# A change to a kernel

A Trainium2 kernel in raw Bass. Each change is traced through the code before it is run; then its result is given, and at the end why.

## The inputs

From the reference program:

~~~python
kernel_name = 'mk_metaformer_d2_conv_nchw1024_r4_f7f9a3'
~~~

The reference program's inputs, by name, type and shape:

~~~text
x: float32 [32, 256, 14, 14]
L0_conv_c1_centroids: float32 [64, 16, 4]
L0_conv_c1_lut: float32 [64, 16, 64]
L0_conv_c1_invt: float32 []
L0_conv_c2_centroids: float32 [64, 16, 9]
L0_conv_c2_lut: float32 [64, 16, 64]
L0_conv_c2_invt: float32 []
L0_conv_c3_centroids: float32 [16, 16, 4]
L0_conv_c3_lut: float32 [16, 16, 256]
L0_conv_c3_invt: float32 []
L0_conv_bn1_g: float32 [64]
L0_conv_bn1_b: float32 [64]
L0_conv_bn2_g: float32 [64]
L0_conv_bn2_b: float32 [64]
L0_conv_bn3_g: float32 [256]
L0_conv_bn3_b: float32 [256]
L0_ffn_router_w: float32 [32, 256]
L0_ffn_expert_weights: float32 [32, 256, 256]
L1_conv_W1: float32 [8, 16, 256]
L1_conv_b1: float32 [8, 16]
L1_conv_W2: float32 [8, 256, 16]
L1_conv_b2: float32 [8, 256]
L1_conv_Wg: float32 [8, 256]
L1_conv_bg: float32 [8]
L1_ffn_Wm: float32 [256, 256]
L1_ffn_bm: float32 [256]
L1_ffn_expert_emb: float32 [32, 16]
L1_ffn_W1: float32 [16, 32, 128]
L1_ffn_b1: float32 [16, 128]
L1_ffn_W2: float32 [16, 128, 32]
L1_ffn_b2: float32 [16, 32]
L1_ffn_Wo: float32 [256, 256]
L1_ffn_bo: float32 [256]
~~~

## The kernel

This version passes the check below. Parts that the changes do not touch are left out, as marked.

~~~python
from contextlib import ExitStack
import concourse.bass as bass
from concourse import mybir
F32 = mybir.dt.float32
F32R = mybir.dt.float32r
U32 = mybir.dt.uint32
ALU = mybir.AluOpType
ACT = mybir.ActivationFunctionType
AX = mybir.AxisListType
B, C, HH = 32, 256, 14
HW = HH * HH
IMGS = 2
CH = IMGS * HW
T = B // IMGS
SUB = 98
NSUB = CH // SUB
# ... lines 17 to 20 left out
E0 = 32
NH, NE, HD, HID = 8, 16, 32, 128
NEG = -3.0e38
EPS_LN_C, EPS_LN_T = 1e-6, 1e-5
def wait(eng, sem, value):
    if not (isinstance(value, int) and value <= 0):
        eng.wait_ge(sem, value)
def staged(eng, front, back, count=T, slots=1, late=None):
    def step(s, i=0):
        for k in range(slots):
            for lag, part in enumerate((front, back, late)):
                t = s - lag
                if part is not None and (t >= 0 if isinstance(i, int) else True) and t < count:
                    part(k, i * 2 + t, i + t // 2, t % 2)
# ... lines 35 to 46 left out
def build(nc, x, c1T, c2T, c3T, invts, lut1, lut2, lut3, bn1, bn2, bn3, routerT, w_moe,
          se_w1T, se_b1, se_w2T, se_b2, se_wgT, se_bg, wm, bm, emb, w1, b1, w2, b2, wo, bo, out):
    with ExitStack() as ctx:
        def sb(name, shape, dt=F32):
            return ctx.enter_context(nc.sbuf_tensor(name, shape, dt))
        def sem(name):
            return nc.alloc_semaphore(name=name)
# ... lines 54 to 61 left out
        V = sb("V", [128, 2, T, CH])
# ... lines 63 to 66 left out
        xs, vv = xv[:, 0], xv[:, 1]
        sq = sb("sq", [128, 2, CH])
        rs = sb("rs", [128, CH])
# ... lines 70 to 82 left out
        mean_w = sb("mean_w", [128, 128])
        ident = sb("ident", [128, 128])
# ... lines 85 to 108 left out
        eps_t = sb("eps_t", [128, 1])
        ps_ctx = ctx.enter_context(ExitStack())
        psMO = ps_ctx.enter_context(nc.psum_tensor("psMO", [128, 2, 512], F32))
        psN = ps_ctx.enter_context(nc.psum_tensor("psN", [128, 2, 512], F32))
        ps4 = ps_ctx.enter_context(nc.psum_tensor("ps4", [128, 4, 512], F32))
        psM, psO = psMO[:, 0], psMO[:, 1]
# ... lines 115 to 245 left out
        class Centroids:
# ... lines 247 to 259 left out
            def scale(self, eng):
# ... lines 261 to 295 left out
        class Norm:
# ... lines 297 to 300 left out
                    sem(f"{name}_{x}") for x in ("mean", "dev", "sqr", "var", "log", "rstd", "done"))
# ... lines 302 to 309 left out
            def act_square(self, eng, t, d):
                wait(eng, self.dev, t + 1)
                eng.activation(sq[:], d, ACT.Square).then_inc(self.sqr, 1)
            def pe_var(self, eng, t):
                wait(eng, self.sqr, t + 1)
                for h in range(2):
                    m = eng.matmul(self.bank[:, 0:CH], mean_w[:], sq[:, h], start=(h == 0), stop=(h == 1))
                m.then_inc(self.var, 1)
            def act_rstd(self, eng, t):
                wait(eng, self.var, t + 1)
                wait(eng, self.done, t)
                eng.activation(rs[:], self.bank[:, 0:CH], ACT.Ln, bias=self.eps[:, 0:1]).then_inc(self.log, 1)
                wait(eng, self.log, t + 1)
                eng.activation(rs[:], rs[:], ACT.Exp, scale=-0.5).then_inc(self.rstd, 1)
            def dve_norm(self, eng, t, d, dst):
                wait_alone(eng, self.rstd, t + 1)
                return eng.tensor_tensor(dst, d, rs[:].unsqueeze(1).to_broadcast([128, 2, CH]), ALU.mult)
        def bn_coefs(name, halves, P, gb):
            s = sem(f"{name}_bn")
            with nc.Block() as block:
                @block.vector
                def _(eng):
# ... lines 332 to 341 left out
                    eng.tensor_tensor(bnb[0:P, 0:halves], g[:, :, 1], bnt[0:P, 0:halves], ALU.subtract).then_inc(s, 1)
                @block.scalar
                def _(eng):
                    eng.wait_ge(s, 1)
                    eng.activation(bnt[0:P, 0:halves], aggr[0:P, 0:halves, 1], ACT.Ln,
                                   bias=eps_t[0:P, 0:1]).then_inc(s, 1)
                    eng.wait_ge(s, 2)
                    eng.activation(bnt[0:P, 0:halves], bnt[0:P, 0:halves], ACT.Exp, scale=-0.5).then_inc(s, 1)
# ... lines 350 to 353 left out
        def amm8(name, first, KP, which, lut_s, blocks, mask, Y, SR):
            per = 64 // blocks
            with phase() as c2:
                def sb2(n, shape, dt=F32):
                    return c2.enter_context(nc.sbuf_tensor(f"{name}_{n}", shape, dt))
# ... lines 359 to 378 left out
                S = {x: sem(f"{name}_{x}") for x in (
                    "wr", "one", "full", "frow", "xsum", "mean", "dev", "sqr", "sqs", "var", "ln", "rstd", "nrm", "vr", "nsc", "max",
                    "tr", "nmt", "sc", "exp", "z", "lz", "rec", "bc", "mul", "look", "lut", "out", "st")}
                ld = [sem(f"{name}_ld{u}") for u in range(3)]
                def live(c):
                    return 0 <= c < T
                with nc.Block() as block:
                    @block.sync
                    def _(eng):
                        if not first:
                            pad_store(eng, (0,))
                        for t in range(T):
                            if first:
                                if t == 2:
                                    constants_sync(eng)
                                wait(eng, S["dev"], t - 1)
# ... lines 395 to 415 left out
                    def _(eng):
# ... lines 417 to 427 left out
                        for s in range(T):
                            if first:
                                u = s % 2
                                wait(eng, ld[u], (s // 2 + 1) * 32)
                                wait(eng, S["mean"], s)
# ... lines 433 to 435 left out
                                wait(eng, S["sqr"], s + 1)
                                wait(eng, S["var"], s)
                                eng.tensor_tensor(qh[:], sq[:, 0], sq[:, 1], ALU.add).then_inc(S["sqs"], 1)
                                wait(eng, S["rstd"], s + 1)
                                eng.tensor_tensor(V[:, :, s], V[:, :, s], rs[:].unsqueeze(1).to_broadcast([128, 2, CH]),
                                                  ALU.mult).then_inc(S["nrm"], 1)
                                wait(eng, S["nrm"], s + 1)
                                wait(eng, S["nsc"], (s - 1) * NSUB * 2)
                                eng.tensor_copy(vr[:, u], V[:, :, s]).then_inc(S["vr"], 1)
# ... lines 445 to 450 left out
                    def _(eng):
# ... lines 452 to 533 left out
                        for s in range(T + 4):
# ... lines 535 to 539 left out
                            if first and live(n):
                                wait(eng, S["xsum"], n + 1)
                                wait(eng, S["lz"], n - 2)
                                eng.matmul(psM[:, 0:CH], mean_w[:], xh[:], start=True, stop=True).then_inc(S["mean"], 1)
# ... lines 544 to 556 left out
                            if first and live(n):
                                wait(eng, S["sqs"], n + 1)
                                eng.matmul(psM[:, 0:CH], mean_w[:], qh[:], start=True, stop=True).then_inc(S["var"], 1)
# ... lines 560 to 578 left out
                            if live(f):
# ... lines 580 to 582 left out
                                mm.then_inc(S["tr"], 1)
                    @block.vector
                    def _(eng):
                        def negmax(f, sub):
                            if sub == 0:
                                wait(eng, S["tr"], f)
                            for bank in range(2):
# ... lines 590 to 597 left out
                                eng.tensor_reduce(dst, src, AX.X, ALU.max, negate=True).then_inc(S["max"], 1)
                        def weigh(l, r):
# ... lines 600 to 602 left out
                            eng.tensor_tensor(at8[:, js], exs[:, l % 2, js], ps4[:, :, 0:CH], ALU.mult).then_inc(S["mul"], 1)
# ... lines 604 to 622 left out
                        for s in range(T + 5):
# ... lines 624 to 626 left out
                            if first and live(n):
                                wait(eng, S["mean"], n + 1)
                                eng.tensor_tensor(V[:, :, n], xs[:, n % 2], psM[:, 0:CH].unsqueeze(1).to_broadcast([128, 2, CH]),
                                                  ALU.subtract).then_inc(S["dev"], 1)
# ... lines 631 to 645 left out
                    def _(eng):
                        def expo(m, r):
# ... lines 648 to 650 left out
                            eng.activation(exs[:, m % 2, 4 * r:4 * r + 4], ps4[:, :, 0:CH], ACT.Exp).then_inc(S["exp"], 1)
# ... lines 652 to 655 left out
                        for s in range(T + 4):
# ... lines 657 to 659 left out
                            if first and live(n):
                                wait(eng, S["dev"], n + 1)
                                wait(eng, S["sqs"], n)
                                eng.activation(sq[:], V[:, :, n], ACT.Square).then_inc(S["sqr"], 1)
                            if live(l - 1):
# ... lines 665 to 668 left out
                                eng.activation(Y[:, l - 1], psO[:, 0:HALF], ACT.Copy).then_inc(S["out"], 1)
                            if first and live(n):
                                wait(eng, S["var"], n + 1)
                                wait(eng, S["nrm"], n)
                                eng.activation(rs[:], psM[:, 0:CH], ACT.Ln, bias=eps_c[:, 0:1]).then_inc(S["ln"], 1)
                                wait(eng, S["ln"], n + 1)
                                eng.activation(rs[:], rs[:], ACT.Exp, scale=-0.5).then_inc(S["rstd"], 1)
                            if live(m):
                                expo(m, 1)
                            if live(m):
                                wait(eng, S["z"], m + 1)
                                eng.activation(rzb[:], psM[:, 0:CH], ACT.Ln).then_inc(S["lz"], 1)
                            if live(f):
                                wait(eng, S["tr"], f + 1)
# ... lines 683 to 687 left out
                                eng.activation(dst, src, ACT.Copy).then_inc(S["nmt"], 1)
                            if live(m):
                                wait(eng, S["lz"], m + 1)
                                eng.activation(rzb[:], rzb[:], ACT.Exp, scale=-1.0).then_inc(S["rec"], 1)
        def bn_pairs(name, gb):
            s = sem(f"{name}_bn")
            with nc.Block() as block:
                @block.tensor
                def _(eng):
                    eng.wait_ge(s, 1)
                    eng.matmul(psM[:, 0:2], pair_w[:], aggr[:, 0], start=True, stop=True).then_inc(s, 1)
                @block.vector
                def _(eng):
# ... lines 701 to 703 left out
                    eng.tensor_copy(aggr[:, 1], psM[:, 0:2]).then_inc(s, 1)
# ... lines 705 to 712 left out
                    eng.tensor_tensor(bnb[:, 0:1], gb[:, 1:2], bnt[:, 0:1], ALU.subtract).then_inc(s, 1)
                @block.scalar
                def _(eng):
                    eng.wait_ge(s, 4)
                    eng.activation(bnt[:, 1:2], bnt[:, 1:2], ACT.Ln, bias=eps_t[:, 0:1]).then_inc(s, 1)
                    eng.wait_ge(s, 5)
                    eng.activation(bnt[:, 1:2], bnt[:, 1:2], ACT.Exp, scale=-0.5).then_inc(s, 1)
# ... lines 720 to 724 left out
        s_pad0, s_pad, s_padst = sem("s_pad0"), sem("s_pad"), [sem(f"s_padst{q}") for q in range(PQ)]
# ... lines 726 to 737 left out
        def pad_fill(eng):
            for q in range(PQ):
                eng.wait_ge(s_pad0, q + 1)
                for t in range(q * TQ, (q + 1) * TQ):
                    m = eng.activation(ypad[:, t, 1:1 + HH, 1:1 + HH], YA[:, t].rearrange("p (r w) -> p r w", r=HH), ACT.Relu,
                                       bias=bnb[:, 0:1], scale=bns[:, 0:1])
# ... lines 744 to 748 left out
        with phase() as c2:
            def sb2(n, shape, dt=F32):
                return c2.enter_context(nc.sbuf_tensor(f"c_{n}", shape, dt))
# ... lines 752 to 762 left out
            S = {x: sem(f"c_{x}") for x in (
# ... lines 764 to 766 left out
            with nc.Block() as block:
# ... lines 768 to 783 left out
                def _(eng):
                    for s in range(T + 4):
# ... lines 786 to 839 left out
                        if live(f):
# ... lines 841 to 843 left out
                            mm.then_inc(S["tr"], 1)
# ... lines 845 to 853 left out
                def _(eng):
                    def negmax(f, b):
                        wait(eng, S["nsc"], f * 2 + b + 1)
                        if b == 0:
                            wait(eng, S["tr"], f)
# ... lines 859 to 872 left out
                    for s in range(T + 5):
# ... lines 874 to 879 left out
                        if live(l):
                            wait(eng, S["bc"], l + 1)
                            wait(eng, S["lut"], l)
                            eng.tensor_tensor(at4[:], exs[:, l % 2], ps4[:, :, 0:HALF], ALU.mult).then_inc(S["mul"], 1)
# ... lines 884 to 886 left out
                def _(eng):
                    for s in range(T + 4):
                        n, f, m, l = s, s - 1, s - 2, s - 3
                        if live(m):
                            wait(eng, S["sc"], m + 1)
                            wait(eng, S["mul"], m - 1)
                            eng.activation(exs[:, m % 2], ps4[:, :, 0:HALF], ACT.Exp).then_inc(S["exp"], 1)
                        if live(n):
                            wait(eng, S["sc"], n - 2)
                            wait(eng, S["yr"], n - 2)
                            eng.activation(y[:, n % 3], YB[:, n], ACT.Relu, bias=bnb[:, 0:1], scale=bns[:, 0:1]).then_inc(S["y"], 1)
                        if live(l - 1):
                            wait(eng, S["lut"], l)
                            eng.activation(OUT[:, :, l - 1], psMO[:, :, 0:CH], ACT.Copy).then_inc(S["out"], 1)
                        if live(f):
                            wait(eng, S["tr"], f + 1)
                            eng.activation(nmT[:], psN[:, 0, 0:CH], ACT.Copy).then_inc(S["nmt"], 1)
                        if live(m):
                            wait(eng, S["z"], m + 1)
                            eng.activation(rzb[:], psN[:, 1, 0:HALF], ACT.Ln).then_inc(S["lz"], 1)
                            wait(eng, S["lz"], m + 1)
                            eng.activation(rzb[:], rzb[:], ACT.Exp, scale=-1.0).then_inc(S["rec"], 1)
# ... lines 909 to 911 left out
        Q = {k: sem(f"q_{k}") for k in ("w", "wo", "set", "hi", "mm1", "gel", "put", "got", "acc", "rt")}
        q_wst = sem("q_wst")
        q_ex = [sem(f"q_ex{a}") for a in range(2)]
        q_stk = [sem(f"q_stk{a}") for a in range(2)]
        q_wb = [sem(f"q_wb{a}") for a in range(3)]
        q_st = [sem(f"q_st{a}") for a in range(2)]
# ... lines 918 to 927 left out
        def sbd(name, shape, dt=F32):
            return d_ctx.enter_context(nc.sbuf_tensor(name, shape, dt))
# ... lines 930 to 933 left out
        GC = 2
        NGR = T // GC
        GS = GC * NSUB
        XB = 5
        r_ctx = ExitStack()
        def sbr(name, shape, dt=F32):
            return r_ctx.enter_context(nc.sbuf_tensor(name, shape, dt))
        router_s = sbr("router_s", [128, 2, E0])
        before = sbr("before", [SUB, SUB])
        before_r = sbr("before_r", [SUB, SUB], F32R)
        iota_i = sbr("iota_i", [SUB, E0 + TILES + 1], U32)
        rev = sbr("rev", [SUB, E0])
        tiles_f = sbr("tiles_f", [E0, TILES])
        expert_f = sbr("expert_f", [E0, 1])
        xnb = sbr("xnb", [SUB, XB, NSUB, C])
        dl = sbr("dl", [SUB, GS, E0])
        exa = sbr("exa", [SUB, GS, E0])
        am = sbr("am", [SUB, GS, E0])
        sc2 = sbr("sc2", [SUB, GS, E0])
        MK = sbr("MK", [SUB, 2, GS, E0])
        MS = sbr("MS", [SUB, GS, E0], F32R)
        MM = sbr("MM", [SUB, 2, GS, E0])
        mx = sbr("mx", [SUB, 6, GS])
        sl = sbr("sl", [SUB, 2, GS])
        rows_s = sbr("rows_s", [SUB, 2, E0])
        st = sbr("st", [E0, 2, 3])
        col = sbr("col", [E0, 8])
        vec = sbr("vec", [E0, 3])
# ... lines 962 to 971 stand in the diff
        d_sc = [sem(f"d_sc{b}") for b in range(XB)]
        def freed_by(e):
            last = 0
            for h in range(2):
                lo, hi = max(512 * e, T * CH * h), min(512 * e + 512, T * CH * (h + 1))
                if lo < hi:
                    last = max(last, (hi - 1 - T * CH * h) // CH + 1)
            return last
        def of_chunk(t):
            return V[:, :, t]
        with nc.Block() as block:
            @block.sync
            def _(eng):
                eng.dma_start(router_s[:], routerT.rearrange("(h p) e -> p h e", p=128)).then_inc(D["w"], 16)
                todo = sorted(range(E0), key=lambda e: (freed_by(e), e))
                def weights(chunks):
                    while todo and freed_by(todo[0]) <= chunks:
                        e = todo.pop(0)
                        wait(eng, D["pre"], freed_by(e))
                        eng.dma_start(w_moe_s[:, 512 * e:512 * e + 512].rearrange("p (h c) -> p h c", h=2),
                                      w_moe[e].rearrange("(h p) c -> p h c", p=128)).then_inc(D["wm"], 16)
                for t in range(T):
                    wait(eng, D["x1"], t - 1)
                    for h in range(2):
                        eng.dma_start(xs[:, t % 2, h].rearrange("p (b w) -> p b w", b=IMGS), x_v[t, :, h]).then_inc(d_ld[t % 2], 16)
# ... lines 997 to 1000 left out
            def _(eng):
                eng.memset(before[:], 1.0).then_inc(D["set"], 1)
# ... lines 1003 to 1006 left out
                eng.memset(owned[:], 0.0).then_inc(D["set"], 1)
                eng.wait_ge(D["set"], 2)
                eng.affine_select(out=before[:], in_=before[:], compare_op=ALU.is_ge, fill=0.0, base=-1,
                                  pattern=[[1, SUB]], channel_multiplier=-1).then_inc(D["set"], 1)
# ... lines 1011 to 1013 left out
                eng.wait_ge(D["set"], 3)
                eng.tensor_copy(before_r[:], before[:]).then_inc(D["const"], 1)
                eng.wait_ge(s_zf, ZQ * 16)
                for t in range(T):
                    wait(eng, D["slot"], t // GC + 1)
                    wait(eng, D["ev"], 2 * (t + 1))
                    for s in range(NSUB):
                        for j in range(2):
                            eng.indirect_dma_start(
                                xg_d.ap(), bass.IndirectOffsetOnAxis(ap=SLOT[:, t * NSUB + s, j:j + 1], axis=0),
                                xnb[:, t % XB, s], None).then_inc(d_sc[t % XB], 16)
                for b in range(XB):
                    eng.wait_ge(d_sc[b], (T - b + XB - 1) // XB * 16 * NSUB * 2)
            @block.vector
            def _(eng):
                count = [0]
                def step(ins):
                    ins.then_inc(D["chain"], 1)
                    count[0] += 1
                    eng.wait_ge(D["chain"], count[0])
                def many(i):
                    return mx[:, i].unsqueeze(2).to_broadcast([SUB, GS, E0])
                def residual_in(t):
                    for h in range(2):
                        m = eng.scalar_tensor_tensor(out=pre[t % 2][:, h], in0=OUT[:, h, t], scalar=bns[:, h:h + 1],
                                                     in1=V[:, h, t], op0=ALU.mult, op1=ALU.add)
                    m.then_inc(D["pre"], 1)
                def residual(t):
# ... lines 1042 to 1063 stand in the diff
                    step(eng.scalar_tensor_tensor(out=am[:], in0=dl[:], scalar=0.0, in1=revb, op0=ALU.is_equal, op1=ALU.mult))
                    step(eng.tensor_reduce(mx[:, 1], am[:], AX.X, ALU.max))
                    step(eng.tensor_tensor(MK[:, 0], am[:], many(1), ALU.is_equal))
                    step(eng.scalar_tensor_tensor(out=sc2[:], in0=MK[:, 0], scalar=NEG, in1=dl[:], op0=ALU.mult, op1=ALU.add))
                def second_best(g):
                    wait(eng, D["e2"], g)
                    eng.tensor_reduce(mx[:, 2], sc2[:], AX.X, ALU.max).then_inc(D["top"], 1)
                    eng.wait_ge(D["top"], g + 1)
                    step(eng.tensor_tensor(am[:], sc2[:], many(2), ALU.is_equal))
                    step(eng.tensor_tensor(am[:], am[:], revb, ALU.mult))
                    step(eng.tensor_reduce(mx[:, 3], am[:], AX.X, ALU.max))
                    step(eng.tensor_tensor(MK[:, 1], am[:], many(3), ALU.is_equal))
                    wait(eng, D["rank"], g)
                    eng.tensor_tensor(MS[:], MK[:, 0], MK[:, 1], ALU.add).then_inc(D["mask"], 1)
                def grow(g):
                    old, new = st[:, g % 2], st[:, (g + 1) % 2]
                    eng.tensor_tensor(vec[:, 0:1], old[:, 0:1], old[:, 2:3], ALU.add)
                    eng.scalar_tensor_tensor(out=vec[:, 1:2], in0=old[:, 1:2], scalar=float(ROWS), in1=old[:, 2:3],
                                             op0=ALU.mult, op1=ALU.add)
                    wait(eng, D["tot"], g + 1)
                    step(eng.tensor_tensor(new[:, 0:1], old[:, 0:1], tot_ps, ALU.add))
                    step(eng.tensor_scalar(col[:, 0:1], new[:, 0:1], 1.0 / ROWS, (ROWS - 1) / (2.0 * ROWS), ALU.mult, ALU.add))
                    step(eng.tensor_scalar(col[:, 1:2], col[:, 0:1], 8388608.0, None, ALU.add))
                    step(eng.tensor_scalar(new[:, 1:2], col[:, 1:2], -8388608.0, None, ALU.add))
                    step(eng.tensor_tensor(col[:, 2:3], new[:, 1:2], old[:, 1:2], ALU.subtract))
                    eng.tensor_scalar(rhs_n[:], before[0:E0, 0:E0], col[:, 2:3], old[:, 1:2], ALU.mult, ALU.add).then_inc(D["rhsn"], 1)
                def place(g):
# ... lines 1091 to 1095 left out
                    eng.tensor_tensor(rhs_v[:], ident[0:E0, 0:E0].unsqueeze(1).to_broadcast([E0, 3, E0]),
                                      vec[:].unsqueeze(2).to_broadcast([E0, 3, E0]), ALU.mult).then_inc(D["rhsv"], 1)
                    step(eng.tensor_tensor(col[:, 4:5], col[:, 3:4], col[:, 2:3], ALU.add))
                    step(eng.scalar_tensor_tensor(out=col[:, 6:7], in0=col[:, 2:3], scalar=1.0, in1=vec[:, 2:3],
                                                  op0=ALU.min, op1=ALU.mult))
                    step(eng.tensor_tensor(new[:, 2:3], old[:, 2:3], col[:, 6:7], ALU.add))
                def slots(g):
                    pos = psP[0:SUB, 0:GS * E0].rearrange("p (s e) -> p s e", e=E0)
                    def row(i):
                        return rows_s[:, i].unsqueeze(1).to_broadcast([SUB, GS, E0])
                    wait(eng, D["rowv"], g + 1)
                    wait(eng, D["rank"], g + 1)
                    step(eng.tensor_tensor(am[:], pos, row(0), ALU.is_ge))
                    step(eng.tensor_tensor(am[:], am[:], row(1), ALU.mult))
                    step(eng.tensor_tensor(am[:], am[:], pos, ALU.add))
                    step(eng.tensor_tensor(MM[:], MK[:], am[:].unsqueeze(1).to_broadcast([SUB, 2, GS, E0]), ALU.mult))
                    step(eng.tensor_reduce(sl[:], MM[:], AX.X, ALU.add))
                    part = slice(g * GS, (g + 1) * GS)
                    eng.tensor_copy(SLOT[:, part].rearrange("p s j -> p j s"), sl[:]).then_inc(D["slot"], 1)
                def shares(g):
                    part = slice(g * GS, (g + 1) * GS)
                    wait(eng, D["exp"], g + 1)
                    wait(eng, D["e2"], g + 1)
                    step(eng.tensor_reduce(mx[:, 4], exa[:], AX.X, ALU.add))
                    step(eng.reciprocal(P12[:, part, 0], mx[:, 4]))
                    eng.tensor_tensor(P12[:, part, 1], mx[:, 5], P12[:, part, 0], ALU.mult)
                    step(eng.scalar_tensor_tensor(out=owned[:], in0=tiles_f[:], scalar=col[:, 3:4], in1=owned[:],
                                                  op0=ALU.is_lt, op1=ALU.add))
# ... lines 1124 to 1144 stand in the diff
                        shares(g - 1)
                    if not placing and g >= 0:
                        best(g)
                        second_best(g)
                shares(NGR - 1)
                eng.tensor_scalar(owned[:], owned[:], -1.0, float(NGR), ALU.mult, ALU.add).then_inc(D["own"], 1)
                eng.wait_ge(D["eid"], 1)
                eng.tensor_copy(EID[:], psP[0:1, 0:TILES])
            @block.scalar
            def _(eng):
                def relu(t):
                    wait(eng, D["pre"], t + 1)
# ... lines 1157 to 1195 stand in the diff
                        wait(eng, D["top"], g + 1)
# ... lines 1197 to 1230 stand in the diff
                def totals(g):
                    wait(eng, D["mask"], g + 1)
                    wait(eng, D["slot"], g)
                    for k in range(GS):
                        m = eng.matmul(tot_ps, MS[:, k].bitcast(F32), ones_c[0:SUB], start=(k == 0), stop=(k == GS - 1))
                    m.then_inc(D["tot"], 1)
                def next_tile(g):
                    wait(eng, D["rhsn"], g + 1)
                    eng.matmul(nb_ps, rhs_n[:], ones_c[0:E0], start=True, stop=True).then_inc(D["nb"], 1)
                def ranks(g):
                    wait(eng, D["rhsv"], g + 1)
                    eng.matmul(psP[0:SUB, 0:GS * E0], before_r[:], MS[:].rearrange("p s e -> p (s e)"), start=True, stop=False)
                    for k in range(GS - 1):
                        eng.matmul(psP[0:SUB, (k + 1) * E0:GS * E0], ones_r[0:SUB, 0:SUB],
                                   MS[:, k].unsqueeze(1).to_broadcast([SUB, GS - 1 - k, E0]), start=False, stop=False)
                    eng.matmul(psP[0:SUB, 0:GS * E0], ones_f[0:E0, 0:SUB],
                               rhs_v[:, 0].unsqueeze(1).to_broadcast([E0, GS, E0]), start=False, stop=True).then_inc(D["rank"], 1)
# ... lines 1248 to 1255 stand in the diff
                    if 0 <= f < T:
# ... lines 1257 to 1272 stand in the diff
        X = {k: sem(f"x_{k}") for k in ("tr", "ev", "mm", "y")}
        x_ld = [sem(f"x_ld{u}") for u in range(2)]
        x_st = [sem(f"x_st{u}") for u in range(2)]
        PAIRS = TILES // 2
        xr = vv[:].rearrange("p u h c -> p (u h c)")[:, 0:4 * C].rearrange("p (u r c) -> p u r c", u=2, r=2)
        xt = xs[:].rearrange("p u h c -> p (u h c)")[:, 0:4 * C].rearrange("p (u r c) -> p u r c", u=2, r=2)
        yr = [b[:].rearrange("p h c -> p (h c)")[:, 0:2 * C] for b in (ex, sq)]
        with nc.Block() as block:
            @block.sync
            def _(eng):
                def front(k, t, n, u):
                    wait(eng, X["tr"], t - 1)
                    eng.dma_start(xr[:, u], xg_d.ap()[at_chunk(t, 2 * ROWS)].rearrange("(r p) c -> p r c", p=ROWS)).then_inc(x_ld[u], 16)
                staged(eng, front, None, PAIRS, 1)
            @block.tensor
            def _(eng):
                def front(k, t, n, u):
                    wait_alone(eng, x_ld[u], (n + 1) * 16)
                    wait_alone(eng, X["ev"], t - 1)
                    for r in range(2):
                        for h in range(2):
                            m = eng.transpose(psS[:, u, (2 * r + h) * 128:(2 * r + h + 1) * 128],
                                              xr[:, u, r, h * 128:(h + 1) * 128], ident[:])
                    m.then_inc(X["tr"], 1)
                def experts_of(tiles):
                    return nc.values_load_multi_w_load_instructions(
                        EID[:, tiles], [mybir.EngineType.PE], min_val=0, max_val=E0 - 1)[1]
                def back(t, u, experts):
                    wait(eng, X["ev"], t + 1)
                    wait(eng, X["y"], t - 1)
# ... lines 1303 to 1306 left out
                    m.then_inc(X["mm"], 1)
# ... lines 1308 to 1323 left out
            def _(eng):
                def front(k, t, n, u):
                    wait(eng, X["tr"], t + 1)
                    wait(eng, X["mm"], t - 1)
                    eng.activation(xt[:, u].rearrange("p r c -> p (r c)"), psS[:, u], ACT.Copy).then_inc(X["ev"], 1)
                def late(k, t, n, u):
                    wait(eng, X["y"], t + 1)
# ... lines 1331 to 1336 left out
            def _(eng):
                def back(k, t, n, u):
                    wait(eng, X["mm"], t + 1)
                    wait(eng, x_st[u], n * 16)
                    eng.tensor_copy(yr[u], psZ[:, u]).then_inc(X["y"], 1)
# ... lines 1342 to 1348 left out
        def early_tile(i):
            src = rz[:].rearrange("p h c -> p (h c)") if i < 0 else BIG[:, 2 * T * CH + 4 * CH:]
            at_ = max(i, 0) * 512
# ... lines 1352 to 1365 left out
        def route(eng, r, steps):
            L = lambda i: route_tile(r, i)
            S_ = lambda i: rs16[:, i]
            many = lambda i: rs16[:, i].unsqueeze(2).to_broadcast([SUB, NSUB * NH, NE])
# ... lines 1370 to 1413 left out
        def route_store(eng, r, use):
            wait(eng, Q["got"], use + 1)
            for c, at_, off, n in GATE_STORES[r]:
                eng.dma_start(wt_d.ap()[c].rearrange("h e n -> (h e) n")[:, at_:at_ + n], wts[:, off:off + n]).then_inc(q_wst, 16)
        H = {k: sem(f"h_{k}") for k in ("w", "set", "scl", "w0", "y", "tr", "x2", "mean1", "dev1", "sq1", "var1", "log1", "rstd1", "n1",
# ... lines 1419 to 1421 left out
        h_g = [sem(f"h_g{b}") for b in range(GB)]
        f_hst = sem("f_hst")
        f_wst = [sem(f"f_wst{u}") for u in range(2)]
# ... lines 1425 to 1452 left out
        psL, psE = ps4[0:SUB, 2], ps4[:, 3]
# ... lines 1454 to 1461 left out
        with nc.Block() as block:
            @block.sync
            def _(eng):
# ... lines 1465 to 1468 left out
                eng.wait_ge(H["set"], 1)
# ... lines 1470 to 1494 left out
            def _(eng):
                eng.memset(embd[:], 0.0).then_inc(H["set"], 1)
                eng.iota(rev_i[:], pattern=[[-1, NE]], base=NE, channel_multiplier=0).then_inc(Q["set"], 1)
                eng.wait_ge(Q["set"], 1)
                eng.tensor_copy(rev16[:], rev_i[:]).then_inc(Q["set"], 1)
                eng.memset(foldm[:], 0.0).then_inc(Q["set"], 1)
                for r in range(4):
                    eng.wait_ge(Q["set"], r + 3)
                    eng.affine_select(out=foldm[:], in_=foldm[:], compare_op=ALU.not_equal, fill=1.0,
                                      base=-32 * r, pattern=[[-1, HD]], channel_multiplier=1).then_inc(Q["set"], 1)
# ... lines 1505 to 1511 left out
                def split(c):
# ... lines 1513 to 1516 left out
                    eng.tensor_tensor(hs_r[:, 1], hs[:, c % 2], hs_r[:, 0].bitcast(F32), ALU.subtract).then_inc(H["lo"], 1)
# ... lines 1518 to 1524 left out
            def _(eng):
# ... lines 1526 to 1534 left out
                def add_experts(c):
                    wait(eng, H["tr"], c + 1)
                    eng.tensor_tensor(V[:, :, c], V[:, :, c], psN[:, :, 0:CH], ALU.add).then_inc(H["x2"], 1)
                def deviation_1(c):
                    wait(eng, H["mean1"], c + 1)
                    eng.tensor_tensor(OUT[:, :, c], V[:, :, c], both(psM[:, 0:CH]), ALU.subtract).then_inc(H["dev1"], 1)
                def normalise_1(c):
                    wait(eng, H["rstd1"], c + 1)
                    eng.tensor_tensor(OUT[:, :, c], OUT[:, :, c], both(rs[:]), ALU.mult).then_inc(H["n1"], 1)
                    wait(eng, H["n1"], c + 1)
                    eng.tensor_reduce(YS[:, c], OUT[:, :, c].rearrange("p h (b w) -> p h b w", b=IMGS), AX.X, ALU.add).then_inc(H["ys"], 1)
                def gate_max(c):
                    wait(eng, H["gate"], c + 1)
                    eng.tensor_reduce(gs[:, 0:1], gate_ps, AX.X, ALU.max, negate=True).then_inc(H["max"], 1)
# ... lines 1549 to 1569 left out
                def deviation_2(c):
                    wait(eng, H["mean2"], c + 1)
                    wait(eng, H["lin"], c - 1)
                    eng.tensor_tensor(vv[:, c % 2], V[:, :, c], both(psO[:, 0:CH]), ALU.subtract).then_inc(H["dev2"], 1)
                def normalise_2(c):
                    wait(eng, H["rstd2"], c + 1)
                    eng.tensor_tensor(vv[:, c % 2], vv[:, c % 2], both(rs2), ALU.mult).then_inc(H["n2"], 1)
                def choose(c):
                    lgs = psL.rearrange("p (s e) -> p s e", e=NE)
                    wait(eng, H["lgd"], c + 1)
                    eng.tensor_reduce(mxf[:], lgs, AX.X, ALU.max).then_inc(H["mx"], 1)
                    wait(eng, H["mx"], c + 1)
                    wait(eng, H["exp"], c)
                    eng.tensor_tensor(dlf[:], lgs, mxf[:].unsqueeze(2).to_broadcast([SUB, NSUB * NH, NE]),
                                      ALU.subtract).then_inc(H["dl"], 1)
# ... lines 1585 to 1587 left out
                for s in range(1, T + 7):
# ... lines 1589 to 1613 left out
                    if s in (4, 5):
                        eng.wait_ge(Q["hi"], 1)
                        rows = slice(32 if s == 4 else 96, 64 if s == 4 else 128)
                        eng.tensor_tensor(w1_r[rows], w1_s[rows], w1_r[rows].bitcast(F32), ALU.subtract).then_inc(Q["hi"], 1)
                        eng.wait_ge(Q["set"], 2)
# ... lines 1619 to 1624 left out
            def _(eng):
                def weigh_first(c):
                    wait(eng, h_g[c % GB], (c // GB + 1) * 16 * NSUB * 2)
                    wait(eng, H["tr"], c - 1)
# ... lines 1629 to 1631 left out
                def square_1(c):
                    wait(eng, H["dev1"], c + 1)
                    wait(eng, H["var1"], c)
                    eng.activation(sq[:], OUT[:, :, c], ACT.Square).then_inc(H["sq1"], 1)
                def square_2(c):
                    wait(eng, H["dev2"], c + 1)
                    wait(eng, H["var2"], c)
                    eng.activation(sq2[:], vv[:, c % 2], ACT.Square).then_inc(H["sq2"], 1)
                def inverse_1(c):
                    wait(eng, H["var1"], c + 1)
                    wait(eng, H["n1"], c)
                    eng.activation(rs[:], psM[:, 0:CH], ACT.Ln, bias=eps_c[:, 0:1]).then_inc(H["log1"], 1)
                    wait(eng, H["log1"], c + 1)
                    eng.activation(rs[:], rs[:], ACT.Exp, scale=-0.5).then_inc(H["rstd1"], 1)
                def inverse_2(c):
                    wait(eng, H["var2"], c + 1)
                    wait(eng, H["n2"], c)
                    eng.activation(rs2, psO[:, 0:CH], ACT.Ln, bias=eps_t[:, 0:1]).then_inc(H["log2"], 1)
                    wait(eng, H["log2"], c + 1)
                    eng.activation(rs2, rs2, ACT.Exp, scale=-0.5).then_inc(H["rstd2"], 1)
                def heads(c):
                    wait(eng, H["lin"], c + 1)
                    wait(eng, H["lo"], c - 1)
                    wait(eng, H["lgd"], c - 1)
# ... lines 1656 to 1658 left out
                def gate_exp(c):
                    wait(eng, H["max"], c + 1)
                    eng.activation(gate[:, 0], gate_ps, ACT.Exp, bias=gs[:, 0:1], accum_out=gs[:, 1:2]).then_inc(H["gexp"], 1)
                    eng.activation(hid[:], hid_ps, ACT.Relu, bias=b1t[:, 0:1]).then_inc(H["hid"], 1)
                def gate_turned(c):
                    wait(eng, H["gtr"], c + 1)
                    eng.activation(gT[:], gt_ps, ACT.Copy).then_inc(H["gt"], 1)
                def sigmoid_exp(c):
                    wait(eng, H["w2"], c + 1)
                    wait(eng, H["sig"], 2 * c)
                    eng.activation(sg[:], sg_ps.rearrange("p (h b) -> p h b", h=2), ACT.Exp, scale=-1.0).then_inc(H["sgx"], 1)
                def weights_exp(c):
                    wait(eng, H["dl"], c + 1)
                    wait(eng, f_wst[c % 2], c // 2 * 16)
                    eng.activation(exf[:, c % 2], dlf[:], ACT.Exp).then_inc(H["exp"], 1)
# ... lines 1674 to 1696 left out
            def _(eng):
                def turn(c):
                    wait(eng, H["x2"], c)
                    for s in range(NSUB):
                        if s % 2 == 0:
                            wait(eng, H["y"], 2 * c + s // 2 + 1)
                        for h in range(2):
                            m = eng.transpose(psN[:, h, s * SUB:(s + 1) * SUB], yn[:, c % 2, s, h * 128:(h + 1) * 128],
                                              ident[0:SUB, 0:SUB])
                    m.then_inc(H["tr"], 1)
# ... lines 1707 to 1737 left out
                def gate_turn(c):
                    wait(eng, H["div"], 2 * c + 2)
                    wait(eng, H["hid"], c + 1)
                    eng.transpose(gt_ps, gate[:, 1], ident[0:IMGS, 0:IMGS]).then_inc(H["gtr"], 1)
# ... lines 1742 to 1759 left out
                def logits(c):
                    wait(eng, H["hs"], c + 1)
                    wait(eng, H["dl"], c)
                    for s in range(NSUB):
                        for m_ in range(2):
                            dst = psL[:, s * HE + m_ * 64:s * HE + m_ * 64 + 64]
                            m = eng.matmul(dst, hs[:, c % 2, m_, s * SUB:(s + 1) * SUB],
                                           embd[:].rearrange("p a e -> p (a e)"), start=True, stop=True)
                    m.then_inc(H["lgd"], 1)
# ... lines 1769 to 1869 left out
        with nc.Block() as block:
# ... lines 1871 to 1955 left out
            def _(eng):
                eng.preload_act_table_set("gelu_and_others")
                for m in range(4 * NG):
# ... lines 1959 to 1961 left out
                    eng.activation(hid[:, m % 8], psA[m % 3][:], ACT.Gelu,
                                   bias=b1_s[:, m % 16:m % 16 + 1]).then_inc(Q["gel"], 1)
# ... lines 1964 to 2051 left out
~~~

## The check

Each version is built for the chip and then run in the instruction-level simulator with its race detector on. The run must end, and the outputs must be finite and agree with the reference within bounds. A version can fail by a data race, a semaphore race, a deadlock, NaN or inf, wrong values, a read of memory that it has not written, or a refusal by the build. The simulator fills memory that was never written with NaN and refuses most reads of bytes that still belong to an earlier tile.

## Change 1, to the kernel above

~~~diff
--- before.py
+++ after.py
@@ -962,10 +962,17 @@
         rhs_n = sbr("rhs_n", [E0, E0])
         rhs_v = sbr("rhs_v", [E0, 3, E0])
         owned = sbr("owned", [E0, TILES])
+        EM = E0 + 1
+        router_c = sbr("router_c", [128, 2, EM])
+        neg_mean = sbr("neg_mean", [SUB, T, NSUB])
+        sq_sum = sbr("sq_sum", [SUB, T, NSUB])
+        rstd = sbr("rstd", [SUB, T, NSUB])
+        shift = sbr("shift", [SUB, T, NSUB])
         pre = [at[:], rz[:]]
         psL, psP = psN[:, 0], psN[:, 1]
+        psLG = [psL, psM]
         tot_ps, nb_ps, rows_ps = psP[0:E0, 480:481], psP[0:E0, 481:482], psP[0:SUB, 288:288 + 2 * E0]
-        D = {k: sem(f"d_{k}") for k in ("w", "set", "const", "pre", "relu", "x1", "mean", "dev", "sqr", "var", "log", "rstd", "nrm",
+        D = {k: sem(f"d_{k}") for k in ("w", "set", "const", "pre", "relu", "x1", "mean", "sqr", "log", "rstd", "shift", "wmean", "wc",
                                         "tr", "lgd", "ev", "dl", "exp", "top", "e2", "mask", "tot", "rank", "rhsn", "nb", "rhsv", "rows",
                                         "rowv", "slot", "own", "eid", "chain", "wm")}
         d_ld = [sem(f"d_ld{u}") for u in range(2)]
@@ -1042,22 +1049,29 @@
                     wait(eng, d_ld[t % 2], (t // 2 + 1) * 32)
                     wait(eng, D["relu"], t + 1)
                     eng.tensor_tensor(of_chunk(t), xs[:, t % 2], pre[t % 2], ALU.add).then_inc(D["x1"], 1)
-                def deviation(t):
-                    wait(eng, D["mean"], t + 1)
-                    wait(eng, D["lgd"], t - 1)
-                    eng.tensor_tensor(vv[:, t % 2], of_chunk(t), psM[:, 0:CH].unsqueeze(1).to_broadcast([128, 2, CH]),
-                                      ALU.subtract).then_inc(D["dev"], 1)
-                def normalise(t):
-                    wait(eng, D["rstd"], t + 1)
-                    eng.tensor_tensor(vv[:, t % 2], vv[:, t % 2], rs[:].unsqueeze(1).to_broadcast([128, 2, CH]),
-                                      ALU.mult).then_inc(D["nrm"], 1)
+                def centre_router():
+                    eng.wait_ge(D["wmean"], 1)
+                    eng.tensor_tensor(router_c[:, :, 0:E0], router_s[:], psO[:, 0:E0].unsqueeze(1).to_broadcast([128, 2, E0]), ALU.subtract)
+                    eng.tensor_copy(router_c[:, :, E0], mean_w[:, 0:2]).then_inc(D["wc"], 1)
+                def logits(g):
+                    return psLG[g % 2][0:SUB, 0:GS * EM].rearrange("p (s e) -> p s e", e=EM)
+                def means(f):
+                    wait(eng, D["lgd"], f + 1)
+                    at_ = f % GC * NSUB
+                    eng.tensor_scalar(neg_mean[:, f], logits(f // GC)[:, at_:at_ + NSUB, E0], -1.0, None, ALU.mult).then_inc(D["mean"], 1)
+                def shifts(n):
+                    wait(eng, D["rstd"], n + 1)
+                    eng.tensor_tensor(shift[:, n], neg_mean[:, n], rstd[:, n], ALU.mult).then_inc(D["shift"], 1)
                 revb = rev[:].unsqueeze(1).to_broadcast([SUB, GS, E0])
-                lgs = psL[0:SUB, 0:GS * E0].rearrange("p (s e) -> p s e", e=E0)
                 def best(g):
                     wait(eng, D["lgd"], GC * (g + 1))
+                    wait(eng, D["rstd"], GC * (g + 1))
                     wait(eng, D["exp"], g)
+                    lgs = logits(g)[:, :, 0:E0]
+                    scale = rstd[:, GC * g:GC * g + GC].rearrange("p t k -> p (t k)").unsqueeze(2).to_broadcast([SUB, GS, E0])
                     step(eng.tensor_reduce(mx[:, 0], lgs, AX.X, ALU.max))
-                    eng.tensor_tensor(dl[:], lgs, many(0), ALU.subtract).then_inc(D["dl"], 1)
+                    step(eng.tensor_tensor(dl[:], lgs, many(0), ALU.subtract))
+                    eng.tensor_tensor(dl[:], dl[:], scale, ALU.mult).then_inc(D["dl"], 1)
                     eng.wait_ge(D["dl"], g + 1)
                     if g == 0:
                         eng.wait_ge(D["const"], 1)
@@ -1124,21 +1138,22 @@
                     step(eng.scalar_tensor_tensor(out=owned[:], in0=tiles_f[:], scalar=col[:, 4:5], in1=owned[:],
                                                   op0=ALU.is_ge, op1=ALU.add))
                 residual_in(0)
+                centre_router()
                 for s in range(T + GC + 1):
-                    f, n = s - 2, s - 1
+                    f, n = s - 1, s - 2
                     g, placing = (s - 1) // GC - 1, s % GC == 0
-                    if 0 <= f < T:
-                        normalise(f)
-                    if 0 <= n < T:
-                        deviation(n)
                     if placing and g >= 0:
                         grow(g)
                     if s < T:
                         residual(s)
+                    if 0 <= n < T:
+                        shifts(n)
                     if placing and g >= 0:
                         place(g)
                     if s + 1 < T:
                         residual_in(s + 1)
+                    if 0 <= f < T:
+                        means(f)
                     if placing and g >= 0:
                         slots(g)
                     if not placing and g > 0:
@@ -1157,39 +1172,42 @@
                     for h in range(2):
                         m = eng.activation(pre[t % 2][:, h], pre[t % 2][:, h], ACT.Relu, bias=bnb[:, h:h + 1])
                     m.then_inc(D["relu"], 1)
+                def in_bank(t, k):
+                    return ps4[0:SUB, 2 * (t % 2) + k // 2, k % 2 * C:k % 2 * C + C]
+                def squares(f):
+                    wait(eng, D["mean"], f + 1)
+                    wait(eng, D["tr"], 2 * (f + 1))
+                    for k in range(NSUB):
+                        m = eng.activation(sq[0:SUB, k % 2, 0:C], in_bank(f, k), ACT.Square, bias=neg_mean[:, f, k:k + 1],
+                                           accum_out=sq_sum[:, f, k:k + 1])
+                    m.then_inc(D["sqr"], 1)
                 def inverse(n):
-                    wait(eng, D["var"], n + 1)
-                    wait(eng, D["nrm"], n)
-                    eng.activation(rs[:], psO[:, 0:CH], ACT.Ln, bias=eps_t[:, 0:1]).then_inc(D["log"], 1)
+                    wait(eng, D["sqr"], n + 1)
+                    eng.activation(rstd[:, n], sq_sum[:, n], ACT.Ln, bias=eps_t[0:SUB, 0:1], scale=1.0 / C).then_inc(D["log"], 1)
                     wait(eng, D["log"], n + 1)
-                    eng.activation(rs[:], rs[:], ACT.Exp, scale=-0.5).then_inc(D["rstd"], 1)
-                def evacuate(f, k):
-                    if k == 0:
-                        wait(eng, d_sc[f % XB], f // XB * 16 * NSUB * 2)
-                    wait(eng, D["tr"], 2 * f + k + 1)
-                    eng.activation(xnb[:, f % XB, 2 * k:2 * k + 2].rearrange("p s c -> p (s c)"),
-                                   ps4[0:SUB, 2 * (f % 2) + k], ACT.Copy).then_inc(D["ev"], 1)
+                    eng.activation(rstd[:, n], rstd[:, n], ACT.Exp, scale=-0.5).then_inc(D["rstd"], 1)
+                def evacuate(n):
+                    wait(eng, d_sc[n % XB], n // XB * 16 * NSUB * 2)
+                    wait(eng, D["shift"], n + 1)
+                    for k in range(NSUB):
+                        m = eng.activation(xnb[:, n % XB, k], in_bank(n, k), ACT.Identity, bias=shift[:, n, k:k + 1],
+                                           scale=rstd[:, n, k:k + 1])
+                        if k % 2 == 1:
+                            m.then_inc(D["ev"], 1)
                 relu(0)
                 for s in range(T + GC + 1):
-                    f, n = s - 2, s - 1
+                    f, n = s - 1, s - 2
                     g, placing = (s - 1) // GC - 1, s % GC == 0
                     if 0 <= n < T:
-                        wait(eng, D["dev"], n + 1)
-                        wait(eng, D["var"], n)
-                        eng.activation(sq[:], vv[:, n % 2], ACT.Square).then_inc(D["sqr"], 1)
-                    if 0 <= f < T:
-                        evacuate(f, 0)
-                    if placing and 0 <= n < T:
                         inverse(n)
+                        evacuate(n)
                     if placing and g >= 0:
                         wait(eng, D["rows"], g + 1)
                         eng.activation(rows_s[:].rearrange("p i e -> p (i e)"), rows_ps, ACT.Copy).then_inc(D["rowv"], 1)
                     if s + 1 < T:
                         relu(s + 1)
                     if 0 <= f < T:
-                        evacuate(f, 1)
-                    if not placing and 0 <= n < T:
-                        inverse(n)
+                        squares(f)
                     if not placing and g >= 0:
                         wait(eng, D["dl"], g + 1)
                         eng.activation(exa[:], dl[:], ACT.Exp).then_inc(D["exp"], 1)
@@ -1197,34 +1215,26 @@
                         eng.activation(mx[:, 5], mx[:, 2], ACT.Exp).then_inc(D["e2"], 1)
             @block.tensor
             def _(eng):
-                def mean(t):
-                    wait(eng, D["x1"], t + 1)
-                    wait(eng, D["dev"], t)
+                def router_mean():
                     for h in range(2):
-                        m = eng.matmul(psM[:, 0:CH], mean_w[:], V[:, h, t], start=(h == 0), stop=(h == 1))
-                    m.then_inc(D["mean"], 1)
-                def variance(n):
-                    wait(eng, D["sqr"], n + 1)
-                    wait(eng, D["log"], n)
-                    for h in range(2):
-                        m = eng.matmul(psO[:, 0:CH], mean_w[:], sq[:, h], start=(h == 0), stop=(h == 1))
-                    m.then_inc(D["var"], 1)
+                        m = eng.matmul(psO[:, 0:E0], mean_w[:], router_s[:, h], start=(h == 0), stop=(h == 1))
+                    m.then_inc(D["wmean"], 1)
                 def turn(f, half):
                     if half == 0:
-                        wait(eng, D["nrm"], f + 1)
+                        wait(eng, D["x1"], f + 1)
                         wait(eng, D["ev"], 2 * (f - 1))
                         if f % GC == 0:
-                            wait(eng, D["dl"], f // GC)
+                            wait(eng, D["dl"], f // GC - 1)
                     for k in (2 * half, 2 * half + 1):
                         cols = slice(k * SUB, (k + 1) * SUB)
                         for h in range(2):
                             m = eng.transpose(ps4[0:SUB, 2 * (f % 2) + k // 2, (k % 2) * C + h * 128:(k % 2) * C + h * 128 + 128],
-                                              vv[:, f % 2, h, cols], ident[:])
+                                              V[:, h, f, cols], ident[:])
                         if k % 2 == 1:
                             m.then_inc(D["tr"], 1)
-                        at_ = (f % GC * NSUB + k) * E0
+                        at_ = (f % GC * NSUB + k) * EM
                         for h in range(2):
-                            m = eng.matmul(psL[0:SUB, at_:at_ + E0], vv[:, f % 2, h, cols], router_s[:, h],
+                            m = eng.matmul(psLG[f // GC % 2][0:SUB, at_:at_ + EM], V[:, h, f, cols], router_c[:, h],
                                            start=(h == 0), stop=(h == 1))
                     if half == 1:
                         m.then_inc(D["lgd"], 1)
@@ -1248,8 +1258,10 @@
                     eng.matmul(rows_ps, ones_f[0:E0, 0:SUB], rhs_v[:, 1:3].rearrange("p i e -> p (i e)"),
                                start=True, stop=True).then_inc(D["rows"], 1)
                 eng.wait_ge(D["w"], 16)
+                router_mean()
+                eng.wait_ge(D["wc"], 1)
                 for s in range(T + GC + 1):
-                    f, n = s - 2, s - 1
+                    f = s - 1
                     g, placing = (s - 1) // GC - 1, s % GC == 0
                     if placing and g >= 0:
                         totals(g)
@@ -1257,16 +1269,10 @@
                         turn(f, 0)
                     if placing and g >= 0:
                         next_tile(g)
-                    if placing and 0 <= n < T:
-                        variance(n)
+                    if 0 <= f < T:
+                        turn(f, 1)
                     if placing and g >= 0:
                         ranks(g)
-                    if 0 <= f < T:
-                        turn(f, 1)
-                    if not placing and 0 <= n < T:
-                        variance(n)
-                    if s < T:
-                        mean(s)
                 eng.wait_ge(D["own"], 1)
                 eng.matmul(psP[0:1, 0:TILES], expert_f[:], owned[:], start=True, stop=True).then_inc(D["eid"], 1)
         r_ctx.close()
~~~

### Trace

1. The hunks in order.
 - Declarations: adds `router_c` [128,2,33], `neg_mean`, `sq_sum`, `rstd`, `shift` (each [98,16,4]) and `psLG = [psL, psM]`. Semaphores `dev`, `var`, `nrm` go; `shift`, `wmean`, `wc` arrive.
 - Vector helpers: `deviation` and `normalise` go. `centre_router` reads psO. `means` reads column 32 of each logit block. `shifts` is added. `best` subtracts the maximum and then scales by `rstd`.
 - Vector loop: f = s-1, n = s-2. Order is grow, residual, shifts, place, residual_in, means, slots.
 - Scalar: `squares` reads ps4 with `accum_out`, `inverse` works on [98,4], and `evacuate` applies scale and bias into `xnb`.
 - Tensor: `mean` and `variance` become one `router_mean` into psO. `turn` reads V, writes ps4, and writes 33-column blocks to psL or psM by group parity. Its `dl` wait drops by one.
 - Tensor loop: totals, turn half 0, next_tile, turn half 1, ranks.

2. Does the algebra hold? Summing mean_w times router_s over both halves gives the mean over channels of each router column on all partitions, given that mean_w holds 1/256, as its use for channel means implies. x·(w - wbar) equals (x - mean)·w. The column from `mean_w[:, 0:2]` gives the mean of x. `squares` accumulates (x - mean)^2 and `scale=1.0 / C` with eps gives Ln(var + eps). `Identity` with scale rstd and bias -mean·rstd normalises. Multiplying dl by a positive rstd keeps zero at the maximum and keeps the order, so the values look right.

3. Who writes the new buffers first? PE waits `D["w"]` 16 and writes psO, then `wmean` becomes 1. Vector writes router_c in two operations, and the second raises `wc`. ScalarE and VectorE queues are strict FIFO, so the first is done too. PE waits `wc` 1 before any turn. neg_mean comes from `means` before `squares` by `mean` f+1; sq_sum by `sqr`; rstd by `rstd`; shift by `shift`. No NaN source appears.

4. Shapes and operands. 8·33 = 264 fp32 columns fit a bank of 512. `sq[0:SUB, k % 2, 0:C]` uses 256 of 392. Bias and scale pointers are [98,1], on the same partitions. `shifts` and the dl scaling are SBUF only, and `best` has one PSUM tensor input. The logit matmuls have K=128, M=98, N=33, all fp32. Growth is 264 + 4·256 = 1288 bytes per partition; the total cannot be formed from the printed lines.

5. Can the loops deadlock? Take s=3.
 - ACT `inverse(1)` needs sqr 2, from `squares(1)` at s=2, which needs `means(1)` at Vector s=2 and lgd 2 from PE s=2.
 - Vector `shifts(1)` needs rstd 2 from that inverse. `evacuate(1)` needs shift 2.
 - `best(0)` needs lgd 2 and rstd 2; both arrive.

 At s=4, PE `totals(0)` needs mask 1 (Vector s=3), and `turn(3,0)` needs x1 4 and ev 4 (evacuate(1), ACT s=3). `next_tile` needs rhsn from `grow(0)`. `turn(3,1)` precedes `ranks(0)`, which needs rhsv from `place(0)`, itself after `shifts(2)`, whose rstd 3 is reachable. `rows` then frees ACT, and relu(5) waits for residual_in(5) after place. No cycle. At the end, s=17 and s=18, n=15 is still evacuated at s=17, and totals(7) runs at s=18.

6. The xnb ring. `evacuate(5)` at s=7 needs d_sc[0] at 128 from t=0, which needs slot 1 (s=4) and ev 2. Odd k gives two increments per chunk, matching `2 * (t + 1)`. This holds.

7. The ps4 banks. `turn(f)` writes banks 2·(f%2) and the next one, last read by `squares(f-2)` and `evacuate(f-2)`. It waits ev 2(f-1), that is, all of evacuate(f-2). `squares(f)` waits tr 2(f+1), so both banks are complete, and turn(f+1) uses the other pair. These are ordered.

8. The logit banks between groups. `best(0)` reads psL while turn(2) and turn(3) write psM. turn(4) returns to psL and waits `dl` 1, raised after the last read of lgs. `means(1)` on psL precedes best(0) on Vector, so it is covered. The wait reduced by one is sound.

9. The logit bank inside a group is new: `means(f)` with even f reads it before turn(f+1) has filled the second half. What orders `means(f)` with `turn(f+1)`? The only printed waits of turn(f+1) are x1 f+2 and ev 2f; the `dl` wait is only for even chunks. Vector at s = f+1 runs residual(f+1), which raises x1 to f+2, then residual_in(f+2), and only later `means(f)`. So x1 does not order it, and evacuate(f-1) needs shift f, also issued before means(f).

10. Step 9 is too broad for later chunks. turn(3) is at PE s=4, behind `totals(0)`, which waits mask 1. That comes from `second_best(0)` at Vector s=3, after means(2) at s=3. The middle case turn(9) at s=10 sits behind totals(3), mask 4, from s=9 after means(8). The last, turn(15) at s=16, sits behind totals(6), mask 7, after means(14). These are ordered by accident of `mask`.

11. The first group has no such cover. turn(1) is at PE s=2, where g = (2-1)//2 - 1 = -1, so totals is skipped. ev 0 is dropped by `wait`, and 1 % 2 skips `dl`. Only x1 2 remains, raised by residual(1). Vector then runs residual_in(2), two 392-element operations, and means(0), which reads `psL[0:98]` columns 32, 65, 98 and 131. Meanwhile PE writes psL columns 132 to 263. The bytes are disjoint, but the bank and all four quadrants are the same.

12. Does disjointness excuse it? The Trainium skill's PSUM page says that two engines on one bank and quadrant at once raise a collision even with disjoint columns, and that the guard must be by bank. The kernel elsewhere orders whole banks: `totals` waits `slot` g although its column 480 is outside the columns that `slots` reads. In time, turn(1) starts at x1 2 and has 8 transposes and 8 logit matmuls to do, while means(0) follows about two vector operations later, so an overlap is plausible too.

13. Other banks. psO is written only by router_mean, before any read. psP still follows rank, rows, rowv and slot. With the `nrm` and `dev` waits gone, vv has no printed user in this block.

14. Weighing: values, counts and progress hold. The fault found is the PSUM bank conflict between `means(0)` and the logit matmuls of `turn(1)` in psL, with no semaphore path between them. It should be met near the start of the routing block, before outputs are compared. The remaining doubt is whether the detector works at bank granularity. The forecast is a data race.

Verdict before the run: it fails with a data race (chance of passing: 24 in 100).

### Result

The version failed with a data race.

~~~text
PsumBankConflict: PSUM bank conflict (core 0): DVE READ(psN) and the earlier PE WRITE(psN) both use PSUM bank 2, partitions 0-31, and nothing orders them: the earlier instruction is PE instruction #3278 and engine DVE is only synchronized with PE instructions through #3266.
Prior Instruction I-8770 :  PE Matmult out=[dt.float32@psN_set+198:[[1024, 98], [1, 33]]] in=[dt.float32@router_c_set+33:[[66, 128], [1, 33]], dt.float32@V_set+6860:[[12544, 128], [1, 98]]] start_tensor_calc=False stop_tensor_calc=True tile_size=(128, 128) tile_position=(0, 0) 
Current Instruction I-7598 : DVE TensorScalarPtr wait:S[d_lgd]>=1 out=[dt.float32@neg_mean_set:[[64, 98], [1, 4]]] in=[dt.float32@psN_set+32:[[1024, 98], [33, 4]], -1] op0=AluOpType.mult reverse0=False op1=AluOpType.bypass reverse1=False apply_transpose=False is_tensor_scalar_addr=False is_scalar_tensor_tensor=False is_tensor_tensor_scan=False negate_second_output=False  update:S[d_mean]++1
~~~

## Why change 1 failed

Another version passed the same check. Against the failing version (the hunks that bear on the fault; one other is left out):

~~~diff
--- before.py
+++ after.py
@@ -968,11 +968,13 @@
         sq_sum = sbr("sq_sum", [SUB, T, NSUB])
         rstd = sbr("rstd", [SUB, T, NSUB])
         shift = sbr("shift", [SUB, T, NSUB])
+        lgs = sbr("lgs", [SUB, GS, E0])
         pre = [at[:], rz[:]]
         psL, psP = psN[:, 0], psN[:, 1]
         psLG = [psL, psM]
+        unused = vv[0:SUB].rearrange("p u h c -> p (u h c)")[:, 0:NSUB * C].rearrange("p (k c) -> p k c", k=NSUB)
         tot_ps, nb_ps, rows_ps = psP[0:E0, 480:481], psP[0:E0, 481:482], psP[0:SUB, 288:288 + 2 * E0]
-        D = {k: sem(f"d_{k}") for k in ("w", "set", "const", "pre", "relu", "x1", "mean", "sqr", "log", "rstd", "shift", "wmean", "wc",
+        D = {k: sem(f"d_{k}") for k in ("w", "set", "const", "pre", "relu", "x1", "mean", "sqr", "log", "rstd", "shift", "lgs", "wmean", "wc",
                                         "tr", "lgd", "ev", "dl", "exp", "top", "e2", "mask", "tot", "rank", "rhsn", "nb", "rhsv", "rows",
                                         "rowv", "slot", "own", "eid", "chain", "wm")}
         d_ld = [sem(f"d_ld{u}") for u in range(2)]
@@ -1053,25 +1055,23 @@
                     eng.wait_ge(D["wmean"], 1)
                     eng.tensor_tensor(router_c[:, :, 0:E0], router_s[:], psO[:, 0:E0].unsqueeze(1).to_broadcast([128, 2, E0]), ALU.subtract)
                     eng.tensor_copy(router_c[:, :, E0], mean_w[:, 0:2]).then_inc(D["wc"], 1)
-                def logits(g):
-                    return psLG[g % 2][0:SUB, 0:GS * EM].rearrange("p (s e) -> p s e", e=EM)
+                def logits(t):
+                    return psLG[t % 2][0:SUB, 0:NSUB * EM].rearrange("p (s e) -> p s e", e=EM)
                 def means(f):
                     wait(eng, D["lgd"], f + 1)
-                    at_ = f % GC * NSUB
-                    eng.tensor_scalar(neg_mean[:, f], logits(f // GC)[:, at_:at_ + NSUB, E0], -1.0, None, ALU.mult).then_inc(D["mean"], 1)
+                    eng.tensor_scalar(neg_mean[:, f], logits(f)[:, :, E0], -1.0, None, ALU.mult).then_inc(D["mean"], 1)
                 def shifts(n):
                     wait(eng, D["rstd"], n + 1)
+                    at_ = n % GC * NSUB
                     eng.tensor_tensor(shift[:, n], neg_mean[:, n], rstd[:, n], ALU.mult).then_inc(D["shift"], 1)
+                    eng.tensor_tensor(lgs[:, at_:at_ + NSUB], logits(n)[:, :, 0:E0],
+                                      rstd[:, n].unsqueeze(2).to_broadcast([SUB, NSUB, E0]), ALU.mult).then_inc(D["lgs"], 1)
                 revb = rev[:].unsqueeze(1).to_broadcast([SUB, GS, E0])
                 def best(g):
-                    wait(eng, D["lgd"], GC * (g + 1))
-                    wait(eng, D["rstd"], GC * (g + 1))
+                    wait(eng, D["lgs"], GC * (g + 1))
                     wait(eng, D["exp"], g)
-                    lgs = logits(g)[:, :, 0:E0]
-                    scale = rstd[:, GC * g:GC * g + GC].rearrange("p t k -> p (t k)").unsqueeze(2).to_broadcast([SUB, GS, E0])
-                    step(eng.tensor_reduce(mx[:, 0], lgs, AX.X, ALU.max))
-                    step(eng.tensor_tensor(dl[:], lgs, many(0), ALU.subtract))
-                    eng.tensor_tensor(dl[:], dl[:], scale, ALU.mult).then_inc(D["dl"], 1)
+                    step(eng.tensor_reduce(mx[:, 0], lgs[:], AX.X, ALU.max))
+                    eng.tensor_tensor(dl[:], lgs[:], many(0), ALU.subtract).then_inc(D["dl"], 1)
                     eng.wait_ge(D["dl"], g + 1)
                     if g == 0:
                         eng.wait_ge(D["const"], 1)
@@ -1223,8 +1223,7 @@
                     if half == 0:
                         wait(eng, D["x1"], f + 1)
                         wait(eng, D["ev"], 2 * (f - 1))
-                        if f % GC == 0:
-                            wait(eng, D["dl"], f // GC - 1)
+                        wait(eng, D["lgs"], f - 1)
                     for k in (2 * half, 2 * half + 1):
                         cols = slice(k * SUB, (k + 1) * SUB)
                         for h in range(2):
@@ -1232,9 +1231,9 @@
                                               V[:, h, f, cols], ident[:])
                         if k % 2 == 1:
                             m.then_inc(D["tr"], 1)
-                        at_ = (f % GC * NSUB + k) * EM
+                        at_ = k * EM
                         for h in range(2):
-                            m = eng.matmul(psLG[f // GC % 2][0:SUB, at_:at_ + EM], V[:, h, f, cols], router_c[:, h],
+                            m = eng.matmul(psLG[f % 2][0:SUB, at_:at_ + EM], V[:, h, f, cols], router_c[:, h],
                                            start=(h == 0), stop=(h == 1))
                     if half == 1:
                         m.then_inc(D["lgd"], 1)
~~~

`means(f)` waits only `D["lgd"]` f+1, then reads psL, while chunks 0 and 1 share that bank through `psLG[f // GC % 2]`. At PE s=2, g is -1, so `totals` is skipped. `turn(1)` has no `dl` wait and its `ev` wait is for 0, so x1 = 2 releases it. Vector raises x1 in `residual(1)`, before `means(0)`.

The message names this pair. Column 198 = (1·4+2)·33, and V offset 6860 = 6272+392+196, so the PE write is chunk 1, k=2, h=1. The DVE read starts at column 32 and waits `S[d_lgd]>=1`. That matmul is the twelfth PE instruction of `turn(1)`, which fits #3278 against #3266.

In the earlier kernel only `best` read the logits, after `GC * (g + 1)` chunks, and the next group waited `dl`.

`psLG[f % 2]` with `logits(t)` puts neighbouring chunks in different banks. `wait(eng, D["lgs"], f - 1)` holds a bank's next writer until `shifts(f-2)`, issued after `means(f-2)`, has read it. This cures the fault.

The deciding rule is in the message and in the Trainium skill's PSUM page: two engines need ordering per bank and quadrant, disjoint columns included. By that page an overlap on a chip raises `PSUM_COLLISION` and can corrupt the read (not run).

The trace in hindsight. Steps 9 to 12 decided it: the bank is shared inside a group, x1 comes too early, and only the first group lacks the `mask` cover. Recounted, the `totals` waits hold: mask 1, 4 and 7 stand before turn(3), turn(9) and turn(15), each raised after means(2), means(8) and means(14). Columns 32, 65, 98, 131 against 132 to 263 and the 1288 bytes also agree. Step 8 is loose in one detail: `turn(3)` does not write psM while `best(0)` reads psL, since `totals(0)` before it waits mask 1, as step 10 says; its conclusion stands. Step 2 rests on the left-out fill of `mean_w`; the overlap in time in step 12 is an estimate. The result settles step 14's doubt: for two engines in one PSUM bank, as here, the checker works by bank and partition group, not by address. It does not test the values of the failing version.

To carry over. When a change adds a read of one chunk's results from a PSUM bank that a group of chunks fills, check that the next chunk's writes to that bank wait for the read, and run the first group by hand, where waits on earlier groups are skipped or already met.
